# A change to a kernel

A Trainium2 kernel in raw Bass for eight cores. Each change is traced through the code before it is run; then its result is given, and at the end why.

## The inputs

From the reference program:

~~~python
kernel_name = 'mk_seq_postln_d1_jaxref_1024_f1c22a'
~~~

The reference program's inputs, by name, type and shape, before any split over the cores:

~~~text
L0_attn_src: float32 [2, 8192, 1024]
L0_attn_ln1_g: float32 [1024]
L0_attn_ln1_b: float32 [1024]
L0_attn_ln2_g: float32 [1024]
L0_attn_ln2_b: float32 [1024]
L0_attn_W1: float32 [1024, 4096]
L0_attn_b1: float32 [4096]
L0_attn_W2: float32 [4096, 1024]
L0_attn_b2: float32 [1024]
L0_ffn_Wg: float32 [8, 1024]
L0_ffn_bg: float32 [8]
L0_ffn_w1: float32 [8, 2048, 1024]
L0_ffn_w2: float32 [8, 1024, 1024]
~~~

## The kernel

This version passes the check below. Parts that the changes do not touch are left out, as marked.

~~~python
import numpy as np
import ml_dtypes
import concourse.bass as bass
import concourse.mybir as mybir
from concourse.bass_utils import run_bass_kernel_spmd
F32 = mybir.dt.float32
BF16 = mybir.dt.bfloat16
I32 = mybir.dt.int32
U32 = mybir.dt.uint32
AF = mybir.ActivationFunctionType
ALU = mybir.AluOpType
AX = mybir.AxisListType
NCORES = 8
T = 2048
HALO = 256
TH = T + 2 * HALO
D = 1024
DC = 8
H = 16
S = 8192
DFF = 4096
NHC = DFF // 128
NT = T // 128
NKT = TH // 128
NB = NT // 2
NU = NT * 8
E = 8
MDFF = 2048
LN_EPS = 1e-5
CAP = 640
CT = CAP // 128
CH = CAP // 2
CA = 512
NES = 6
LAG = 3
CB = CAP - CA
TA = CA // 128
NSLOT = E * CAP
ROW = 1088
NOS = 5
NXG = 3
HBANK = (4, 5, 0, 1)
BIG = 4096.0
W_CT = 512
W_F = 520
W_S = 528
W_T = 536
PRE = (0, 1, 2, 4, 6)
SBUF_BASE = 16512
SBUF_END = 229376 - 64
class Bump:
    def __init__(self, lo, hi):
        self.at, self.hi = lo, hi
    def take(self, nbytes):
        o = (self.at + 31) // 32 * 32
        self.at = o + nbytes
        assert self.at <= self.hi, (self.at, self.hi)
        return o
class Builder:
# ... lines 60 to 62 left out
        self.te, self.ve, self.se, self.sy, self.ge = nc.tensor, nc.vector, nc.scalar, nc.sync, nc.gpsimd
# ... lines 64 to 79 left out
        self.dve_ffn()
        self.moe()
    def dram(self):
        nc = self.nc
        def ext(name, shape, dt=F32):
            return nc.dram_tensor(name, shape, dt, kind="ExternalInput").ap()
        self.d_srcTB = ext("srcTB", [NKT, 128, DC, 128])
        self.d_srcP = ext("srcP", [TH, D])
        self.d_w1 = ext("w1", [D, DFF])
        self.d_w2 = ext("w2", [DFF, D])
        self.d_b1T = ext("b1T", [128, NHC])
        self.d_rows = ext("rows", [5, D])
        self.d_bg = ext("bg", [1, E])
        self.d_wgT = ext("wgT", [D, E])
        self.d_mw1 = ext("mw1", [E, D, MDFF])
        self.d_mw2 = ext("mw2", [E, D, D])
        self.d_ident = ext("identm", [128, 128], BF16)
# ... lines 97 to 100 left out
        self.d_out = nc.dram_tensor("out", [T, D], F32, kind="ExternalOutput").ap()
        self.d_y = nc.dram_tensor("y_d", [T, D], F32, kind="Internal").ap()
        self.d_acc = nc.dram_tensor("acc_d", [T, D], F32, kind="Internal").ap()
        self.d_pw1 = nc.dram_tensor("pw1_d", [len(PRE), 128, DC, MDFF], BF16, kind="Internal").ap()
        self.d_pw2 = nc.dram_tensor("pw2_d", [len(PRE), 128, DC, D], BF16, kind="Internal").ap()
        self.d_xg = nc.dram_tensor("xg_d", [NSLOT, ROW // 2], I32, kind="Internal").ap()
    def sbuf(self):
        nc = self.nc
        def at(name, shape, dt, off):
            return nc.alloc_sbuf_tensor_at(name, shape, dt, offset=off).ap()
        cb = Bump(SBUF_BASE, SBUF_BASE + 4352)
        def con(name, shape, dt):
            n = int(np.prod(shape[1:])) * (2 if dt == BF16 else 4)
            return at(name, shape, dt, cb.take(n))
        self.IDENT = con("ident_s", [128, 128], BF16)
# ... lines 116 to 124 left out
        self.VONES = con("vones_s", [128, NKT], BF16)
# ... lines 126 to 139 left out
        self.RD = [con(f"rd{k}_s", [128, 6], F32) for k in range(2)]
# ... lines 141 to 160 left out
        RO = W2O + 65536
# ... lines 162 to 167 left out
        self.G1 = at("g1_s", [128, D], F32, g1o)
        self.B1 = at("b1_s", [128, D], F32, b1o)
        self.UBF = at("ubf", [128, D], BF16, nb.take(2048))
        RA = nb.at
        a = Bump(RA, SBUF_END)
        self.SRCB = at("srcb", [128, 7, DC, 128], BF16, a.take(7 * 2048))
        self.VTOK = at("vtok", [128, 7, H, 65], BF16, a.take(7 * 2080))
        self.SF = at("sf", [128, 6, D], F32, a.take(6 * 4096))
        x = Bump(W2O + 49152, W2O + 65536)
        self.ES = at("es", [128, NES, 1280], BF16, x.take(NES * 2560))
        self.TMP = at("tmpa", [128, 2, 384], F32, a.take(2 * 1536))
        self.ONESF = at("onesf_s", [1, 128], F32, a.take(512))
        self.IDENTF = at("identf_s", [128, 128], F32, a.take(512))
        self.UB2 = [self.UBF, at("ubf2", [128, D], BF16, RA)]
        UTO = RA + 7 * 2048 + 7 * 2080 + 4096
# ... lines 183 to 192 left out
        b.at = UTO
# ... lines 194 to 219 left out
        XGR = [at(f"xgs{k}", [128, CT, ROW // 2 - W_CT], I32, r.take(lists)) for k in range(NXG)]
# ... lines 221 to 228 left out
        self.FSG = at("fsg", [128, 512], BF16, f.take(1024))
        self.FO = at("fo", [128, D], F32, f.take(4096))
        self.PS = nc.alloc_psum_tensor("ps", [128, 8, 512], F32).ap()
        self.PSB = self.PS.bitcast(BF16)
    def sems(self):
        sem = self.nc.alloc_semaphore
        self.c_key = [sem(f"c_key{k}") for k in range(7)]
        self.c_row = [sem(f"c_row{k}") for k in range(6)]
        self.c_ident, self.c_const, self.c_ffc, self.c_b2, self.c_g2 = (
            sem("c_" + x) for x in ("ident", "const", "ffc", "b2", "g2"))
        self.c_w1, self.c_w2, self.c_init = sem("c_w1"), sem("c_w2"), sem("c_init")
        self.c_y = [sem(f"c_y{k}") for k in range(3)]
        self.c_u = [sem(f"c_u{k}") for k in range(4)]
        self.p_ub = sem("p_ub")
        self.c_acc = [sem(f"c_acc{k}") for k in range(4)]
        self.c_res = [sem(f"c_res{k}") for k in range(2)]
        self.c_sc = [sem(f"c_sc{k}") for k in range(3)]
        self.c_pw = [sem(f"c_pw{k}") for k in range(len(PRE))]
        self.c_e1 = [sem(f"c_e1{k}") for k in range(2)]
        self.c_e2 = [sem(f"c_e2{k}") for k in range(2)]
        self.c_d1 = [sem(f"c_d1{k}") for k in range(2)]
        self.c_d2 = [sem(f"c_d2{k}") for k in range(2)]
        self.c_xg = [sem(f"c_xg{k}") for k in range(NXG)]
        self.c_za, self.c_xga, self.c_zb, self.c_xgb = (sem("c_" + x) for x in ("za", "xga", "zb", "xgb"))
        self.c_z, self.v_xt = sem("c_z"), sem("v_xt")
        self.c_ga = [sem(f"c_ga{k}") for k in range(8)]
        self.c_gs = [sem(f"c_gs{k}") for k in range(8)]
        self.c_os = [sem(f"c_os{k}") for k in range(NOS)]
        self.v_own = sem("v_own")
        self.t_max, self.v_max = sem("t_max"), sem("v_max")
        self.t_s4, self.t_s, self.s_p, self.v_mask, self.t_pv = (
            sem(x) for x in ("t_s4", "t_s", "s_p", "v_mask", "t_pv"))
        self.v_div, self.v_y, self.p_val = sem("v_div"), sem("v_y"), sem("p_val")
        self.v_var = [sem(f"v_var{k}") for k in range(3)]
        self.p_rs = [sem(f"p_rs{k}") for k in range(3)]
        self.v_u, self.s_ub, self.t_ut, self.s_ut = (sem(x) for x in ("v_u", "s_ub", "t_ut", "s_ut"))
        self.v_hii, self.v_b2, self.p_res = sem("v_hii"), sem("v_b2"), sem("p_res")
        self.t_h, self.s_h, self.t_ff, self.t_q = (sem(x) for x in ("t_h", "s_h", "t_ff", "t_q"))
        self.v_ff, self.v_res, self.v_x = sem("v_ff"), sem("v_res"), sem("v_x")
        self.s_hi, self.v_lo, self.t_hi, self.s_hiT, self.t_gh, self.t_lo, self.s_loT, self.t_g = (
            sem(x) for x in ("s_hi", "v_lo", "t_hi", "s_hiT", "t_gh", "t_lo", "s_loT", "t_g"))
        self.v_df, self.s_ex, self.v_ind, self.t_cnt, self.v_cum, self.v_slot = (
            sem(x) for x in ("v_df", "s_ex", "v_ind", "t_cnt", "v_cum", "v_slot"))
        self.v_flag, self.p_zero = sem("v_flag"), sem("p_zero")
        self.t_gate, self.t_up, self.s_silu, self.v_ab, self.t_o = (
            sem(x) for x in ("t_gate", "t_up", "s_silu", "v_ab", "t_o"))
        self.v_acc, self.v_mvar, self.p_mrs, self.v_out = (sem(x) for x in ("v_acc", "v_mvar", "p_mrs", "v_out"))
    def own(self, ins):
        self.n_own += 1
        ins.then_inc(self.v_own, 1)
        self.ve.wait_ge(self.v_own, self.n_own)
    def preload_set(self, name):
        from concourse.hw_specs import get_activation_tables
        names = list(get_activation_tables(self.nc.m.arch).keys())
        self.se.add_instruction(mybir.InstLoadActFuncSet(
            name=self.nc.get_next_instruction_name(), act_func_set_id=names.index(name),
            ins=[], outs=[]))
    def stats(self, k, src, var_ready):
        ve = self.ve
        ve.bn_stats(self.ST[k][:, 0:6], src[:, 0:512])
        self.own(ve.bn_stats(self.ST[k][:, 6:12], src[:, 512:1024]))
        self.own(ve.bn_aggr(self.MV[k], self.ST[k]))
        ve.tensor_scalar_add(self.VE[k], self.MV[k][:, 1:2], LN_EPS).then_inc(var_ready, 1)
    def rstd(self, k, ready):
        self.ge.tensor_tensor(self.RS[k], self.VE[k], self.MH, ALU.pow).then_inc(ready, 1)
    def sp_attention(self):
        sy = self.sy
        sy.dma_start(out=self.IDENT, in_=self.d_ident).then_inc(self.c_ident, 16)
        sy.dma_start(out=self.VONES, in_=self.d_vones).then_inc(self.c_const, 16)
        sy.dma_start(out=self.TRI, in_=self.d_tri).then_inc(self.c_const, 16)
        for kt in (2, 0):
            sy.wait_ge(self.c_key[kt], 16)
        for kt in range(6):
            self.load_row(kt)
        for kt in (6, 7):
            sy.wait_ge(self.p_val, kt - 5)
            self.load_row(kt)
        for i in range(NT):
            sy.wait_ge(self.v_y, 3 * i + 3)
            sy.dma_start(out=self.d_y[128 * i:128 * i + 128, :],
                         in_=self.SF[:, (i + 2) % 6]).then_inc(self.c_y[i % 3], 16)
            if i == 0:
                for out, in_ in ((self.SUT, self.d_sut), (self.B1T, self.d_b1T), (self.MISC, self.d_misc),
                                 (self.WG, self.d_wgT.rearrange("(c p) e -> p c e", p=128)),
                                 (self.BG, self.d_bg.broadcast_to([128, E])),
                                 (self.G1, self.d_rows[0:1, :].broadcast_to([128, D])),
                                 (self.B1, self.d_rows[1:2, :].broadcast_to([128, D]))):
                    sy.dma_start(out=out, in_=in_).then_inc(self.c_ffc, 16)
            if i + 8 < NKT:
                sy.wait_ge(self.c_y[i % 3], 16 * (i // 3 + 1))
                self.load_row(i + 8)
            if i in (3, 4):
                self.load_u(i - 3)
    def load_row(self, kt):
        self.sy.dma_start(out=self.SF[:, kt % 6],
                          in_=self.d_srcP[128 * kt:128 * kt + 128, :]).then_inc(self.c_row[kt % 6], 16)
    def load_u(self, t):
        sy = self.sy
        sy.wait_ge(self.c_y[t % 3], 16 * (t // 3 + 1))
        sy.dma_start(out=self.U[t % 4], in_=self.d_y[128 * t:128 * t + 128, :]).then_inc(self.c_u[t % 4], 16)
    def pool_attention(self):
        ge = self.ge
        for kt in (2, 0, 1, 3, 4):
            self.load_key(kt)
        ge.wait_ge(self.c_const, 32)
        for kt in range(3):
            self.build_v(kt)
        self.load_key(5)
        for kt in range(3, 5):
            self.build_v(kt)
        self.load_key(6)
        for i in range(NT):
            if i + 5 < NKT:
                if i >= 2:
                    ge.wait_ge(self.t_pv, 8 * (i - 1))
                self.build_v(i + 5)
            if i >= 1 and i + 6 < NKT:
                ge.wait_ge(self.t_s, 8 * i)
                self.load_key(i + 6)
            if i < 12:
                self.load_w(i)
            elif i >= 14:
                self.load_w(i - 2)
            if i == 14:
                for t in (0, 1):
                    ge.wait_ge(self.v_var[0], t + 1)
                    self.rstd(t, self.p_rs[0])
        self.pool_ub()
    def pool_ub(self):
        ge = self.ge
        ge.wait_ge(self.t_s, NU - 8)
        for t in (0, 1):
            ge.wait_ge(self.v_u, t + 1)
            ge.tensor_copy(self.UB2[t], self.U[t]).then_inc(self.p_ub, 1)
    def load_key(self, kt):
        self.ge.dma_start(out=self.SRCB[:, kt % 7], in_=self.d_srcTB[kt]).then_inc(self.c_key[kt % 7], 16)
    def build_v(self, kt):
        ge, sl = self.ge, kt % 7
        ge.wait_ge(self.c_row[kt % 6], 16 * (kt // 6 + 1))
        ge.tensor_copy(self.VTOK[:, sl, :, 64:65], self.VONES[:, kt:kt + 1].unsqueeze(1).broadcast_to([128, H, 1]))
        ge.tensor_copy(self.VTOK[:, sl, :, 0:64],
                       self.SF[:, kt % 6].rearrange("p (h d) -> p h d", h=H)).then_inc(self.p_val, 1)
    def load_w(self, i):
        if i < 8:
            r = self.d_w1.rearrange("(c p) n -> p c n", p=128)
            self.ge.dma_start(out=self.W1[:, i, :], in_=r[:, i, :]).then_inc(self.c_w1, 16)
        else:
            j = 4 * (i - 8)
            r = self.d_w2.rearrange("(c p) n -> p c n", p=128)
            self.ge.dma_start(out=self.W2[:, j:j + 4, :], in_=r[:, j:j + 4, :]).then_inc(self.c_w2, 16)
    def act_attention(self):
        se = self.se
        self.preload_set("exp_and_others")
        se.wait_ge(self.v_max, 4)
        for n in range(NU):
            b0 = 3 * (n % 2)
            se.wait_ge(self.t_s, n + 1)
            if n >= NES:
                se.wait_ge(self.t_pv, n - NES + 1)
            src = bass.AP(self.PS.tensor, self.PS.offset + 512 * b0, [[4096, 128], [896, 2], [1, 640]])
            se.activation(self.ES[:, n % NES, :].rearrange("p (h k) -> p h k", h=2), src, AF.Exp,
                          bias=self.NEGM).then_inc(self.s_p, 1)
        se.wait_ge(self.p_val, NKT)
        for t in (0, 1):
            se.wait_ge(self.t_ut, t + 1)
            se.copy(self.UT[:, :, 128 * t:128 * t + 128],
                    self.PSB[:, t, :].rearrange("p (c n) -> p c n", c=DC)).then_inc(self.s_ut, 1)
    def pe_attention(self):
        te, PS = self.te, self.PS
        for k in range(4):
            te.wait_ge(self.c_key[k], 16)
        te.matmul(PS[:, 0, :], self.SRCB[0:64, 2, 0, :], self.SRCB[0:64, 0:4, 0, :],
                  start=True, stop=True).then_inc(self.t_max, 1)
        te.wait_ge(self.v_max, 2)
        te.matmul(PS[0:1, 1, 0:128], self.MROW, self.IDENTF, is_transpose=True,
                  start=True, stop=True).then_inc(self.t_max, 1)
        te.wait_ge(self.v_max, 3)
        te.matmul(PS[:, 1, 0:1], self.ONESF, self.MROW[0:1, :], start=True, stop=True).then_inc(self.t_max, 1)
        te.wait_ge(self.v_max, 4)
        for n in range(NU + LAG):
            if n < NU:
                self.pe_scores(n)
            if n >= LAG:
                self.pe_values(n - LAG)
            if n - NU in (0, 1):
                t = n - NU
                te.wait_ge(self.s_p, NU - 1)
                te.wait_ge(self.p_ub, t + 1)
                self.pe_turn(t, self.UB2[t], self.t_ut)
    def pe_scores(self, n):
        te, PS = self.te, self.PS
        i, hp = divmod(n, 8)
        b0 = 3 * (n % 2)
        if hp == 0:
            for j in range(5):
                te.wait_ge(self.c_key[(i + j) % 7], 16 * ((i + j) // 7 + 1))
        if n >= 2:
            te.wait_ge(self.s_p, n - 1)
        for x, (j, hf) in enumerate(((4, 0), (1, 1), (0, 0), (2, 1), (1, 0), (3, 1), (2, 0), (4, 1), (3, 0), (0, 1))):
            col = 896 * hf + 128 * j
            if x == 9:
                te.wait_ge(self.t_s4, n + 1)
            mm = te.matmul(PS[:, b0 + col // 512, col % 512:col % 512 + 128],
                           self.SRCB[64 * hf:64 * hf + 64, (i + j) % 7, hp, :],
                           self.SRCB[64 * hf:64 * hf + 64, (i + 2) % 7, hp, :], start=True, stop=True)
            if x == 0:
                mm.then_inc(self.t_s4, 1)
            if x == 9:
                mm.then_inc(self.t_s, 1)
    def pe_values(self, n):
        te, PS = self.te, self.PS
        i, hp = divmod(n, 8)
        g = 3 * i + hp // 3
        if hp == 0:
            te.wait_ge(self.p_val, i + 5)
        if hp % 3 == 0 and g >= 2:
            te.wait_ge(self.v_div, g - 1)
        te.wait_ge(self.v_mask, n + 1)
        for hf in range(2):
            c0 = 65 * (2 * (hp % 3) + hf)
            for j in range(5):
                mm = te.matmul(PS[:, 6 + g % 2, c0:c0 + 65],
                               self.ES[:, n % NES, 640 * hf + 128 * j:640 * hf + 128 * j + 128],
                               self.VTOK[:, (i + j) % 7, 2 * hp + hf, :], start=(j == 0), stop=(j == 4))
        mm.then_inc(self.t_pv, 1)
    def dve_attention(self):
        ve, PS = self.ve, self.PS
        ve.memset(self.ONESF, 1.0)
        ve.memset(self.ONESB, 1.0)
        ve.memset(self.MH, -0.5)
        ve.memzero(self.CZ)
        ve.memset(self.CO, 1.0)
        ve.wait_ge(self.c_ident, 16)
        ve.tensor_copy(self.IDENTF, self.IDENT).then_inc(self.v_max, 1)
        ve.wait_ge(self.t_max, 1)
        ve.tensor_reduce(self.MROW, PS[:, 0, :], AX.X, ALU.max).then_inc(self.v_max, 1)
        ve.wait_ge(self.t_max, 2)
        ve.tensor_reduce(self.MROW[0:1, :], PS[0:1, 1, 0:128], AX.X, ALU.max).then_inc(self.v_max, 1)
        ve.wait_ge(self.t_max, 3)
        ve.tensor_scalar(self.NEGM, PS[:, 1, 0:1], -1.0, 24.0, ALU.mult, ALU.add).then_inc(self.v_max, 1)
        ve.wait_ge(self.c_const, 32)
        for n in range(NU + 4):
            if 1 <= n < NU + 1:
                self.dve_mask(n - 1)
            if n >= 4 and n % 8 in (6, 1, 3):
                self.dve_divide(n - 4)
            if n == NU - 12:
                for t in (0, 1):
                    ve.wait_ge(self.c_u[t], 16)
                    self.stats(t, self.U[t], self.v_var[0])
            if n == NU - 8:
                ve.wait_ge(self.c_ffc, 112)
                self.affine(0)
            if n == NU - 4:
                self.affine(1)
    def dve_mask(self, n):
        tri = self.TRI.unsqueeze(1).broadcast_to([128, 2, 2, 128])
        e = bass.AP(self.ES.tensor, self.ES.offset + (n % NES) * 1280, [[1280 * NES, 128], [640, 2], [512, 2], [1, 128]])
        self.ve.wait_ge(self.s_p, n + 1)
        self.ve.tensor_mul(e, e, tri).then_inc(self.v_mask, 1)
    def dve_divide(self, n):
        ve = self.ve
        i, hp = divmod(n, 8)
        g, h0 = 3 * i + hp // 3, 6 * (hp // 3)
        nh, k = (6 if hp != 7 else 4), (3 * i + hp // 3) % 2
        p = self.PS[:, 6 + k, 0:65 * nh].rearrange("p (h c) -> p h c", c=65)
        ve.wait_ge(self.t_pv, n + 1)
        self.own(ve.reciprocal(self.RD[k][:, 0:nh], p[:, :, 64]))
        tmp = self.TMP[:, k, 0:64 * nh].rearrange("p (h c) -> p h c", c=64)
        ve.tensor_mul(tmp, p[:, :, 0:64],
                      self.RD[k][:, 0:nh].unsqueeze(2).broadcast_to([128, nh, 64])).then_inc(self.v_div, 1)
        ve.wait_ge(self.v_div, g + 1)
        ve.wait_ge(self.c_row[(i + 2) % 6], 16 * ((i + 2) // 6 + 1))
        ve.wait_ge(self.p_val, i + 3)
        y = self.SF[:, (i + 2) % 6, 64 * h0:64 * (h0 + nh)]
        ve.tensor_add(y, y, self.TMP[:, k, 0:64 * nh]).then_inc(self.v_y, 1)
    def affine(self, t):
        ve, k, u = self.ve, t % 2, self.U[t % 4]
        self.own(ve.scalar_tensor_tensor(u, u, self.MV[k][:, 0:1], self.G1, ALU.subtract, ALU.mult))
        ve.wait_ge(self.p_rs[0], t + 1)
        ve.scalar_tensor_tensor(u, u, self.RS[k], self.B1, ALU.mult, ALU.add).then_inc(self.v_u, 1)
    def sp_ffn(self):
        sy = self.sy
        self.attention_done(sy)
        self.rows_stored(sy)
        sy.dma_start(out=self.B2F, in_=self.d_rows[4:5, :].broadcast_to([3, D])).then_inc(self.c_b2, 16)
        for o, r in ((self.G2, 2), (self.B2L, 3)):
            sy.dma_start(out=o, in_=self.d_rows[r:r + 1, :].broadcast_to([128, D])).then_inc(self.c_g2, 16)
        sy.wait_ge(self.t_ut, 2)
        self.load_u(2)
# ... lines 519 to 522 left out
        for b in range(NB):
            if b > 0:
                self.sp_post(2 * b - 1)
                if b + 1 < NB:
                    for t in (2 * b + 2, 2 * b + 3):
# ... lines 528 to 530 left out
                        self.load_u(t)
            if b + 1 == NB:
                self.sp_first()
            self.sp_post(2 * b)
        self.sp_post(NT - 1)
    def attention_done(self, eng):
        eng.wait_ge(self.t_pv, NU)
        eng.wait_ge(self.s_p, NU)
        eng.wait_ge(self.v_y, 3 * NT)
        eng.wait_ge(self.v_u, 2)
    def rows_stored(self, eng):
        for t in range(NT - 3, NT):
            eng.wait_ge(self.c_y[t % 3], 16 * (t // 3 + 1))
    def load_res(self, t):
        self.sy.dma_start(out=self.SB[t % 2], in_=self.d_srcP[HALO + 128 * t:HALO + 128 * t + 128, :]
                          ).then_inc(self.c_res[t % 2], 16)
    def sp_post(self, t):
        sy = self.sy
        sy.wait_ge(self.v_x, t + 1)
        sy.dma_start(out=self.d_acc[128 * t:128 * t + 128, :], in_=self.U[t % 4]).then_inc(self.c_acc[t % 4], 16)
        if t + 2 < NT:
            sy.wait_ge(self.v_res, t + 1)
            self.load_res(t + 2)
    def sp_first(self):
        sy = self.sy
# ... lines 556 to 558 left out
        self.load_xga()
        sy.wait_ge(self.t_h, NB * NHC)
        self.load_za()
        self.sp_w1e(0)
# ... lines 563 to 566 left out
    def pool_ffn(self):
        ge = self.ge
# ... lines 569 to 575 left out
        for b in range(NB):
            if b > 0:
                self.pool_post(2 * b - 1)
                self.scatter(2 * b - 2)
                if b + 1 < NB:
                    self.pool_prep(2 * b + 2)
                self.scatter(2 * b - 1)
                if b + 1 < NB:
                    self.pool_prep(2 * b + 3)
                    for x in range(2):
                        self.precast(n)
                        n += 1
            else:
                self.pool_prep(2)
                self.pool_prep(3)
            if b + 1 == NB:
                self.pool_first()
            self.pool_post(2 * b)
# ... lines 594 to 605 left out
        ge = self.ge
# ... lines 607 to 619 left out
    def gather(self, e, t, rows, last):
        gi = CT * e + t
        self.ge.indirect_dma_start(
            out=self.GA[gi % 8], out_offset=None, in_=rows,
            in_offset=bass.IndirectOffsetOnAxis(ap=self.XG[e][:, t, W_T - W_CT:W_T - W_CT + 1], axis=0),
            bounds_check=last, oob_is_err=False).then_inc(self.c_ga[gi % 8], 16)
    def pool_res(self, t):
        ge = self.ge
        ge.wait_ge(self.c_res[t % 2], 16 * (t // 2 + 1))
        ge.tensor_add(self.SB[t % 2], self.SB[t % 2], self.B2L).then_inc(self.p_res, 1)
    def pool_prep(self, t):
        self.ge.wait_ge(self.v_var[0], t + 1)
        self.rstd(t % 2, self.p_rs[0])
    def pool_post(self, t):
        ge = self.ge
        ge.wait_ge(self.v_var[1], t + 1)
        self.rstd(2 + t % 2, self.p_rs[1])
        ge.wait_ge(self.v_var[2], t + 1)
        self.rstd(2 + t % 2, self.p_rs[2])
        if t + 2 < NT:
            self.pool_res(t + 2)
    def precast(self, n):
        x, part = divmod(n, 6)
        if part < 4:
            lo = 2 * part
            out = self.d_pw1[x][:, lo:lo + 2, :]
            in_ = self.d_mw1[PRE[x]].rearrange("(c p) n -> p c n", p=128)[:, lo:lo + 2, :]
        else:
            lo = 4 * (part - 4)
            out = self.d_pw2[x][:, lo:lo + 4, :]
            in_ = self.d_mw2[PRE[x]].rearrange("(c p) n -> p c n", p=128)[:, lo:lo + 4, :]
        self.ge.dma_start(out=out, in_=in_).then_inc(self.c_pw[x], 16)
    def scatter(self, t):
        ge = self.ge
        ge.wait_ge(self.v_slot, t + 1)
        ge.wait_ge(self.s_hi, t + 1)
        ge.wait_ge(self.c_init, 16)
        for a in range(2):
            ge.indirect_dma_start(
                out=self.d_xg, out_offset=bass.IndirectOffsetOnAxis(ap=self.SI[t % 3][:, a:a + 1], axis=0),
                in_=self.HII[t % 3], in_offset=None, bounds_check=self.r_slot, oob_is_err=False
            ).then_inc(self.c_sc[t % 3], 16)
    def act_ffn(self):
        se = self.se
# ... lines 664 to 701 left out
    def act_cast(self, t):
        se = self.se
        se.wait_ge(self.v_u, t + 1)
        se.wait_ge(self.t_ut, t)
        se.copy(self.UBF, self.U[t % 4]).then_inc(self.s_ub, 1)
    def act_ut(self, t):
        se, c = self.se, 128 * (t % 2)
        se.wait_ge(self.t_ut, t + 1)
        se.copy(self.UT[:, :, c:c + 128],
                self.PSB[:, 3, :].rearrange("p (c n) -> p c n", c=DC)).then_inc(self.s_ut, 1)
    def act_hi(self, t):
        se = self.se
        se.wait_ge(self.v_x, t + 1)
        if t >= 3:
            se.wait_ge(self.c_sc[t % 3], 32 * (t // 3))
        if t % 3 == 1:
            se.wait_ge(self.c_init, 16)
        se.copy(self.HI[t % 3][:, 0:D], self.U[t % 4]).then_inc(self.s_hi, 1)
    def act_hiT(self, t):
        se = self.se
        se.wait_ge(self.t_hi, t + 1)
        if t > 0:
            se.wait_ge(self.t_g, t)
        se.copy(self.HT, self.PSB[:, 3, :].rearrange("p (c n) -> p c n", c=DC)).then_inc(self.s_hiT, 1)
    def act_loT(self, t):
        se = self.se
        se.wait_ge(self.t_lo, t + 1)
        se.wait_ge(self.t_gh, t + 1)
        se.copy(self.HT, self.PSB[:, 3, :].rearrange("p (c n) -> p c n", c=DC)).then_inc(self.s_loT, 1)
    def act_gate(self, t):
        self.se.wait_ge(self.v_df, t + 1)
        self.se.activation(self.G["ex"], self.G["df"], AF.Tanh, scale=0.5).then_inc(self.s_ex, 1)
# ... lines 734 to 749 left out
    def act_silu_a(self, j):
        se = self.se
        se.wait_ge(self.t_gate, j + 1)
        if j >= 2:
            se.wait_ge(self.v_ab, j - 1)
        se.activation(self.SG[j % 2][:, 0:CA], self.PS[:, j % 2, :], AF.Silu).then_inc(self.s_silu, 1)
    def pe_ffn(self):
        te, PS = self.te, self.PS
# ... lines 758 to 817 left out
    def pe_turn(self, bank, src, done):
        for dc in range(DC):
            mm = self.te.matmul(self.PSB[:, bank, 128 * dc:128 * dc + 128], src[:, 128 * dc:128 * dc + 128], self.IDENT,
                                is_transpose=True, start=True, stop=True)
        mm.then_inc(done, 1)
    def pe_hi(self, t):
        te = self.te
        te.wait_ge(self.s_hi, t + 1)
        if t > 0:
            te.wait_ge(self.s_loT, t)
        if t + 2 < NT:
            te.wait_ge(self.s_ut, min(t // 2 * 2 + 4, NT))
        self.pe_turn(3, self.HI[t % 3], self.t_hi)
    def pe_lo(self, t):
        te = self.te
        te.wait_ge(self.s_hiT, t + 1)
        if t > 0:
            te.wait_ge(self.v_cum, t)
        for dc in range(DC):
            mm = te.matmul(self.PS[:, 2, 0:16], self.HT[:, dc, :], self.WGC[:, dc, :], start=(dc == 0), stop=False)
        mm.then_inc(self.t_gh, 1)
        te.wait_ge(self.v_lo, t + 1)
        self.pe_turn(3, self.LO, self.t_lo)
    def pe_gate(self, t):
        te = self.te
        te.wait_ge(self.s_loT, t + 1)
        for dc in range(DC):
            mm = te.matmul(self.PS[:, 2, 0:8], self.HT[:, dc, :], self.WGC[:, dc, 0:8], start=False,
                           stop=(dc == DC - 1))
        mm.then_inc(self.t_g, 1)
    def pe_count(self, t):
        te = self.te
        te.wait_ge(self.v_ind, t + 1)
        te.matmul(self.PS[:, 2, 16:24], self.SUT, self.G["ind"], start=True, stop=True)
        te.matmul(self.PS[:, 2, 24:32], self.ONESB, self.G["ind"], start=False, stop=True,
                  skip_group_check=True).then_inc(self.t_cnt, 1)
    def pe_first(self):
        te, PS = self.te, self.PS
        pa, pb = NT - 2, NT - 1
        self.wait_w1(0)
        te.wait_ge(self.v_xt, TA)
        te.wait_ge(self.s_h, NB * NHC)
        te.wait_ge(self.v_ff, pa + 1)
        for j in range(DC):
# ... lines 862 to 894 left out
    def pe_rows(self, e, t, bank, n0):
        te = self.te
        for f in range(DC):
            te.wait_ge(self.v_ab, n0 + f + 1)
            for hf in range(2):
                mm = te.matmul(self.PS[:, bank + hf, :], self.AB[:, f, 128 * t:128 * t + 128],
                               self.W2E[e % 2][:, f, 512 * hf:512 * hf + 512], start=(f == 0), stop=(f == DC - 1))
        mm.then_inc(self.t_o, 1)
    def dve_ffn(self):
        ve = self.ve
# ... lines 905 to 949 left out
    def dve_prep(self, t):
        self.ve.wait_ge(self.c_u[t % 4], 16 * (t // 4 + 1))
        self.stats(t % 2, self.U[t % 4], self.v_var[0])
        self.affine(t)
    def dve_post(self, t):
        ve = self.ve
# ... lines 956 to 990 left out
    def dve_ab_a(self, j):
        ve = self.ve
        ve.wait_ge(self.s_silu, j + 1)
        ve.wait_ge(self.t_up, j + 1)
        ve.tensor_mul(self.AB[:, j, 0:CA], self.SG[j % 2][:, 0:CA], self.PS[:, 4 + j % 2, :]).then_inc(self.v_ab, 1)
    def dve_lo(self, t):
        ve = self.ve
        ve.wait_ge(self.s_hi, t + 1)
        if t > 0:
            ve.wait_ge(self.t_lo, t)
        ve.tensor_sub(self.LO, self.U[t % 4], self.HI[t % 3][:, 0:D]).then_inc(self.v_lo, 1)
    def dve_turn(self, out, z, m):
        self.ve.transpose(
            out[:, :, 128 * m:128 * m + 128].rearrange("p j (g b) -> p g j b", b=32),
            z[:, 4 * m:4 * m + 4, :].rearrange("p g (j b) -> p g j b", b=32)).then_inc(self.v_xt, 1)
    def dve_gate(self, t):
        ve, g, PS = self.ve, self.G, self.PS
# ... lines 1008 to 1017 left out
        ve.tensor_tensor(g["mm"][:, 0:1], g["ixf"][:, 0:1], g["ixf"][:, 1:2], ALU.min)
        self.own(ve.tensor_tensor(g["mm"][:, 1:2], g["ixf"][:, 0:1], g["ixf"][:, 1:2], ALU.max))
# ... lines 1020 to 1026 left out
        else:
            ve.wait_ge(self.v_hii, 1 if t % 3 == 0 else 4)
        ve.tensor_scalar(hii[:, W_F:W_F + 16].rearrange("p (a e) -> p a e", a=2), g["ohm"],
                         self.MISC[:, 32 + t:33 + t], BIG, ALU.mult, ALU.add)
# ... lines 1031 to 1038 left out
        ve, g, PS = self.ve, self.G, self.PS
        ve.wait_ge(self.t_cnt, t + 1)
        self.own(ve.tensor_add(g["sl"], PS[:, 2, 16:24], self.BASEC))
# ... lines 1042 to 1050 left out
    def moe(self):
        nc, ve, g = self.nc, self.ve, self.G
        ve.wait_ge(self.v_cum, NT)
        ve.wait_ge(self.v_slot, NT)
        self.own(ve.tensor_sub(g["sl"], self.BASEC, self.MISC[:, 24:32]))
        self.own(ve.tensor_tensor(g["sl"][:, 0:1], g["sl"][:, 0:1], self.CNTA, ALU.max))
        self.own(ve.tensor_reduce(g["df"], g["sl"], AX.X, ALU.max))
        ve.tensor_scalar(self.FLAG, g["df"], float(CAP), None, ALU.is_gt).then_inc(self.v_flag, 1)
        for eng in (self.te, ve, self.se, self.sy, self.ge):
            eng.wait_ge(self.v_flag, 1)
        over = nc.values_load(self.FLAG[0:1, 0:1], min_val=0, max_val=1,
                              skip_runtime_bounds_check_because="written as 0 or 1 by is_gt")
# ... lines 1063 to 1071 left out
        with nc.Else():
# ... lines 1073 to 1076 left out
            self.dve_experts()
    def ffn_done(self, eng):
        eng.wait_ge(self.t_ff, NT)
        eng.wait_ge(self.v_cum, NT)
        eng.wait_ge(self.s_loT, NT)
        for k in range(3):
            eng.wait_ge(self.c_sc[k], 32 * len(range(k, NT, 3)))
        for k in range(4):
            eng.wait_ge(self.c_acc[k], 4 * NT)
    def rows_scattered(self, eng):
        for k in range(3):
            eng.wait_ge(self.c_sc[k], 32 * len(range(k, NT, 3)))
    def acc_stored(self, eng):
        for k in range(4):
            eng.wait_ge(self.c_acc[k], 4 * NT)
    def sp_w1e(self, e):
        x = PRE.index(e)
        self.sy.wait_ge(self.c_pw[x], 96)
        self.sy.dma_start(out=self.W1E[e % 2], in_=self.d_pw1[x]).then_inc(self.c_e1[e % 2], 16)
    def sp_w1e_part(self, e, lo, hi):
        x = PRE.index(e)
        self.sy.wait_ge(self.c_pw[x], 96)
        self.sy.dma_start(out=self.W1E[e % 2][:, lo:hi, :], in_=self.d_pw1[x][:, lo:hi, :]
                          ).then_inc(self.c_e1[e % 2], 16)
    def sp_w2e(self, e):
        self.sy.dma_start(out=self.W2E[e % 2], in_=self.d_pw2[PRE.index(e)]).then_inc(self.c_e2[e % 2], 16)
    def sp_experts(self):
        sy = self.sy
# ... lines 1105 to 1127 left out
    def load_xga(self):
        self.sy.dma_start(
            out=self.XG0[:, 0:TA, :], in_=self.d_xg[0:CA, W_CT:].rearrange("(t p) c -> p t c", p=128)
        ).then_inc(self.c_xga, 16)
    def load_za(self):
        for q in range(4):
            self.sy.dma_start(
                out=self.Z0A[32 * q:32 * q + 32],
                in_=self.d_xg.bitcast(BF16)[0:CA, 256 * q:256 * q + 256].rearrange("(g b) x -> b g x", b=32)
            ).then_inc(self.c_za, 16)
    def load_zb(self):
        for q in range(4):
            self.sy.dma_start(
                out=self.Z0B[32 * q:32 * q + 32],
                in_=self.d_xg.bitcast(BF16)[CA:CAP, 256 * q:256 * q + 256].rearrange("(g b) x -> b g x", b=32)
            ).then_inc(self.c_zb, 16)
    def load_z(self, e):
        for q in range(4):
            self.sy.dma_start(
                out=self.Z[32 * q:32 * q + 32],
                in_=self.d_xg.bitcast(BF16)[CAP * e:CAP * e + CAP, 256 * q:256 * q + 256]
                .rearrange("(g b) x -> b g x", b=32)).then_inc(self.c_z, 16)
    def load_xgb(self):
        self.sy.dma_start(
            out=self.XG0[:, TA:CT, :], in_=self.d_xg[CA:CAP, W_CT:].rearrange("(t p) c -> p t c", p=128)
        ).then_inc(self.c_xgb, 16)
    def load_xg(self, e):
        self.sy.dma_start(
            out=self.XG[e], in_=self.d_xg[CAP * e:CAP * e + CAP, W_CT:].rearrange("(t p) c -> p t c", p=128)
        ).then_inc(self.c_xg[e % NXG], 16)
    def pool_experts(self):
        ge = self.ge
# ... lines 1160 to 1204 left out
    def pool_out(self, gi):
        ge, (e, t) = self.ge, divmod(gi, CT)
        ge.wait_ge(self.v_out, gi + 1)
        ge.indirect_dma_start(
            out=self.d_out,
            out_offset=bass.IndirectOffsetOnAxis(ap=self.XG[e][:, t, W_S - W_CT + e:W_S - W_CT + e + 1], axis=0),
            in_=self.OS[gi % NOS], in_offset=None, bounds_check=self.r_tok, oob_is_err=False
        ).then_inc(self.c_os[gi % NOS], 16)
    def pe_experts(self):
        te, PS = self.te, self.PS
# ... lines 1215 to 1278 left out
    def wait_w1(self, e):
        if e == 1:
            self.te.wait_ge(self.c_e1[1], 32)
        elif e in PRE:
            self.te.wait_ge(self.c_e1[e % 2], 16 * len([x for x in PRE if x <= e and x % 2 == e % 2]))
        else:
            self.te.wait_ge(self.c_d1[e % 2], 64 * len([x for x in range(e + 1) if x not in PRE and x % 2 == e % 2]))
    def wait_w2(self, e):
        if e in PRE:
            self.te.wait_ge(self.c_e2[e % 2], 16 * len([x for x in PRE if x <= e and x % 2 == e % 2]))
        else:
            self.te.wait_ge(self.c_d2[e % 2], 16 * len([x for x in range(e + 1) if x not in PRE and x % 2 == e % 2]))
    def act_experts(self):
        se = self.se
# ... lines 1293 to 1309 left out
        ve, PS = self.ve, self.PS
# ... lines 1311 to 1365 left out
    def dve_rows(self, e, t, bank):
        ve, gi = self.ve, CT * e + t
        ga = self.GA[gi % 8]
        ve.wait_ge(self.t_o, gi + 1)
        ve.wait_ge(self.c_ga[gi % 8], 16 * (gi // 8 + 1))
        ve.scalar_tensor_tensor(
            ga, self.PS[:, bank:bank + 2, :].rearrange("p b n -> p (b n)"),
            self.XG[e].bitcast(F32)[:, t, e:e + 1], ga, ALU.mult, ALU.add).then_inc(self.v_acc, 1)
    def dve_stats(self, gi):
        self.ve.wait_ge(self.v_acc, gi + 1)
        self.stats(gi % 4, self.GA[gi % 8], self.v_mvar)
    def dve_out(self, gi):
        ve, q = self.ve, gi % 4
        ve.wait_ge(self.p_mrs, gi + 1)
        if gi >= NOS:
            ve.wait_ge(self.c_os[gi % NOS], 16 * (gi // NOS))
        ve.tensor_scalar(self.OS[gi % NOS], self.GA[gi % 8], self.MV[q][:, 0:1], self.RS[q],
                         ALU.subtract, ALU.mult).then_inc(self.v_out, 1)
    def sem_dense(self):
        sem = self.nc.alloc_semaphore
        self.f_ld, self.f_st = sem("f_ld"), sem("f_st")
        self.f_tx, self.f_sx, self.f_th, self.f_ss, self.f_va, self.f_to, self.f_vy = (
            sem(x) for x in ("f_tx", "f_sx", "f_th", "f_ss", "f_va", "f_to", "f_vy"))
        self.f_var, self.f_rs, self.f_vo = sem("f_var"), sem("f_rs"), sem("f_vo")
    def pool_dense(self):
        ge = self.ge
# ... lines 1392 to 1434 left out
        te, PS = self.te, self.PS
# ... lines 1436 to 1469 left out
    def act_dense(self):
        se = self.se
        self.ffn_done(se)
        for c in range(4):
            for t in range(4):
                se.wait_ge(self.f_tx, 4 * c + t + 1)
                se.copy(self.FXT[:, :, 128 * t:128 * t + 128],
                        self.PSB[:, 0, :].rearrange("p (c n) -> p c n", c=DC)).then_inc(self.f_sx, 1)
            for e in range(E):
                for j in range(DC):
# ... lines 1480 to 1485 left out
        ve, PS = self.ve, self.PS
# ... lines 1487 to 1510 left out
    def sp_dense(self):
        sy = self.sy
        self.ffn_done(sy)
        for n in range(16):
            sy.wait_ge(self.f_vo, n + 1)
            sy.dma_start(out=self.d_out[128 * n:128 * n + 128, :], in_=self.FO).then_inc(self.f_st, 16)
        sy.wait_ge(self.f_st, 256)
_NC_CACHE = {}
def get_nc():
    if "nc" not in _NC_CACHE:
        _NC_CACHE["nc"] = Builder().nc
    return _NC_CACHE["nc"]
def make_inputs(core, X):
    bf = ml_dtypes.bfloat16
    b, t0 = core // 4, 2048 * (core % 4)
    src = np.asarray(X["L0_attn_src"][b], np.float32)
    pad = np.zeros((TH, D), np.float32)
    lo, hi = max(0, t0 - HALO), min(S, t0 + T + HALO)
    pad[lo - (t0 - HALO):hi - (t0 - HALO)] = src[lo:hi]
    srcTB = np.ascontiguousarray(pad.reshape(NKT, 128, DC, 128).transpose(0, 3, 2, 1))
    inside = (np.arange(TH) + t0 - HALO >= 0) & (np.arange(TH) + t0 - HALO < S)
    vones = inside.reshape(NKT, 128).T.astype(np.float32).astype(bf)
    k = np.arange(128)[:, None]
    q = np.arange(128)[None, :]
    tri = np.stack([(k >= q), (k <= q)], axis=1).astype(np.float32).astype(bf)
    misc = np.zeros((128, 48), np.float32)
    misc[:, 0:16] = np.tile(np.arange(8), 2)[None, :]
    misc[0:3, 16:19] = np.eye(3)
    misc[:, 24:32] = (np.arange(8) * CAP)[None, :]
    misc[:, 32:48] = np.arange(16)[None, :] * 128 + np.arange(128)[:, None] - BIG
    f = lambda n: np.asarray(X[n], np.float32)
    return {
        "srcTB": srcTB,
        "srcP": pad,
        "w1": np.ascontiguousarray(f("L0_attn_W1")),
        "w2": np.ascontiguousarray(f("L0_attn_W2")),
        "b1T": np.ascontiguousarray(f("L0_attn_b1").reshape(NHC, 128).T),
        "rows": np.stack([f("L0_attn_ln1_g"), f("L0_attn_ln1_b"), f("L0_attn_ln2_g"), f("L0_attn_ln2_b"),
                          f("L0_attn_b2")]),
        "bg": f("L0_ffn_bg").reshape(1, E),
        "wgT": np.ascontiguousarray(f("L0_ffn_Wg").T),
        "mw1": np.ascontiguousarray(f("L0_ffn_w1").transpose(0, 2, 1).reshape(E, 4, DC, 32, MDFF)
# ... lines 1553 to 1560 left out
def kernel(**inputs):
    nc = get_nc()
    in_maps = [make_inputs(c, inputs) for c in range(NCORES)]
    res = run_bass_kernel_spmd(nc, in_maps, core_ids=list(range(NCORES)))
    out = np.empty((2, S, D), np.float32)
    for c in range(NCORES):
        b, t0 = c // 4, 2048 * (c % 4)
        out[b, t0:t0 + T] = np.asarray(res.results[c]["out"])
    return out
~~~

## The check

Each version is built for the chip and then run in the instruction-level simulator with its race detector on. The run must end, and the outputs must be finite and agree with the reference within bounds. A version can fail by a data race, a semaphore race, a deadlock, NaN or inf, wrong values, a read of memory that it has not written, or a refusal by the build. The simulator fills memory that was never written with NaN and refuses most reads of bytes that still belong to an earlier tile.

## Change 1, to the kernel above

~~~diff
--- before.py
+++ after.py
@@ -24,6 +24,7 @@
 NKT = TH // 128
 NB = NT // 2
 NU = NT * 8
+NKEY = 8 * (NKT - 5)
 E = 8
 MDFF = 2048
 LN_EPS = 1e-5
@@ -83,7 +84,6 @@
         nc = self.nc
         def ext(name, shape, dt=F32):
             return nc.dram_tensor(name, shape, dt, kind="ExternalInput").ap()
-        self.d_srcTB = ext("srcTB", [NKT, 128, DC, 128])
         self.d_srcP = ext("srcP", [TH, D])
         self.d_w1 = ext("w1", [D, DFF])
         self.d_w2 = ext("w2", [DFF, D])
@@ -171,7 +171,7 @@
         RA = nb.at
         a = Bump(RA, SBUF_END)
         self.SRCB = at("srcb", [128, 7, DC, 128], BF16, a.take(7 * 2048))
-        self.VTOK = at("vtok", [128, 7, H, 65], BF16, a.take(7 * 2080))
+        self.VTOK = at("vtok", [128, 7, DC, 130], BF16, a.take(7 * 2080))
         self.SF = at("sf", [128, 6, D], F32, a.take(6 * 4096))
         x = Bump(W2O + 49152, W2O + 65536)
         self.ES = at("es", [128, NES, 1280], BF16, x.take(NES * 2560))
@@ -232,7 +232,8 @@
         self.PSB = self.PS.bitcast(BF16)
     def sems(self):
         sem = self.nc.alloc_semaphore
-        self.c_key = [sem(f"c_key{k}") for k in range(7)]
+        self.t_k0, self.s_k0, self.v_k0, self.v_kt = (
+            sem(x) for x in ("t_k0", "s_k0", "v_k0", "v_kt"))
         self.c_row = [sem(f"c_row{k}") for k in range(6)]
         self.c_ident, self.c_const, self.c_ffc, self.c_b2, self.c_g2 = (
             sem("c_" + x) for x in ("ident", "const", "ffc", "b2", "g2"))
@@ -296,15 +297,13 @@
         sy.dma_start(out=self.IDENT, in_=self.d_ident).then_inc(self.c_ident, 16)
         sy.dma_start(out=self.VONES, in_=self.d_vones).then_inc(self.c_const, 16)
         sy.dma_start(out=self.TRI, in_=self.d_tri).then_inc(self.c_const, 16)
-        for kt in (2, 0):
-            sy.wait_ge(self.c_key[kt], 16)
         for kt in range(6):
             self.load_row(kt)
         for kt in (6, 7):
             sy.wait_ge(self.p_val, kt - 5)
             self.load_row(kt)
         for i in range(NT):
-            sy.wait_ge(self.v_y, 3 * i + 3)
+            sy.wait_ge(self.v_y, 4 * i + 4)
             sy.dma_start(out=self.d_y[128 * i:128 * i + 128, :],
                          in_=self.SF[:, (i + 2) % 6]).then_inc(self.c_y[i % 3], 16)
             if i == 0:
@@ -328,23 +327,14 @@
         sy.dma_start(out=self.U[t % 4], in_=self.d_y[128 * t:128 * t + 128, :]).then_inc(self.c_u[t % 4], 16)
     def pool_attention(self):
         ge = self.ge
-        for kt in (2, 0, 1, 3, 4):
-            self.load_key(kt)
         ge.wait_ge(self.c_const, 32)
-        for kt in range(3):
+        for kt in range(6):
             self.build_v(kt)
-        self.load_key(5)
-        for kt in range(3, 5):
-            self.build_v(kt)
-        self.load_key(6)
         for i in range(NT):
-            if i + 5 < NKT:
-                if i >= 2:
-                    ge.wait_ge(self.t_pv, 8 * (i - 1))
-                self.build_v(i + 5)
-            if i >= 1 and i + 6 < NKT:
-                ge.wait_ge(self.t_s, 8 * i)
-                self.load_key(i + 6)
+            if i + 6 < NKT:
+                if i >= 1:
+                    ge.wait_ge(self.t_pv, 8 * i)
+                self.build_v(i + 6)
             if i < 12:
                 self.load_w(i)
             elif i >= 14:
@@ -360,14 +350,13 @@
         for t in (0, 1):
             ge.wait_ge(self.v_u, t + 1)
             ge.tensor_copy(self.UB2[t], self.U[t]).then_inc(self.p_ub, 1)
-    def load_key(self, kt):
-        self.ge.dma_start(out=self.SRCB[:, kt % 7], in_=self.d_srcTB[kt]).then_inc(self.c_key[kt % 7], 16)
     def build_v(self, kt):
         ge, sl = self.ge, kt % 7
         ge.wait_ge(self.c_row[kt % 6], 16 * (kt // 6 + 1))
-        ge.tensor_copy(self.VTOK[:, sl, :, 64:65], self.VONES[:, kt:kt + 1].unsqueeze(1).broadcast_to([128, H, 1]))
-        ge.tensor_copy(self.VTOK[:, sl, :, 0:64],
-                       self.SF[:, kt % 6].rearrange("p (h d) -> p h d", h=H)).then_inc(self.p_val, 1)
+        ge.tensor_copy(self.VTOK[:, sl, :, 0:130:129],
+                       self.VONES[:, kt:kt + 1].unsqueeze(1).broadcast_to([128, DC, 2]))
+        ge.tensor_copy(self.VTOK[:, sl, :, 1:129],
+                       self.SF[:, kt % 6].rearrange("p (c n) -> p c n", c=DC)).then_inc(self.p_val, 1)
     def load_w(self, i):
         if i < 8:
             r = self.d_w1.rearrange("(c p) n -> p c n", p=128)
@@ -379,6 +368,9 @@
     def act_attention(self):
         se = self.se
         self.preload_set("exp_and_others")
+        for kt in (0, 2, 4):
+            se.wait_ge(self.t_k0, kt + 1)
+            se.copy(self.SRCB[:, kt], self.PSB[:, 2 + kt, :].rearrange("p (c n) -> p c n", c=DC)).then_inc(self.s_k0, 1)
         se.wait_ge(self.v_max, 4)
         for n in range(NU):
             b0 = 3 * (n % 2)
@@ -395,8 +387,15 @@
                     self.PSB[:, t, :].rearrange("p (c n) -> p c n", c=DC)).then_inc(self.s_ut, 1)
     def pe_attention(self):
         te, PS = self.te, self.PS
-        for k in range(4):
-            te.wait_ge(self.c_key[k], 16)
+        te.wait_ge(self.c_ident, 16)
+        for kt in range(5):
+            te.wait_ge(self.p_val, kt + 1)
+            for hp in range(DC):
+                mm = te.matmul(self.PSB[:, 2 + kt, 128 * hp:128 * hp + 128], self.VTOK[:, kt, hp, 1:129],
+                               self.IDENT, is_transpose=True, start=True, stop=True)
+            mm.then_inc(self.t_k0, 1)
+        te.wait_ge(self.s_k0, 2)
+        te.wait_ge(self.v_k0, 2)
         te.matmul(PS[:, 0, :], self.SRCB[0:64, 2, 0, :], self.SRCB[0:64, 0:4, 0, :],
                   start=True, stop=True).then_inc(self.t_max, 1)
         te.wait_ge(self.v_max, 2)
@@ -419,11 +418,12 @@
         te, PS = self.te, self.PS
         i, hp = divmod(n, 8)
         b0 = 3 * (n % 2)
-        if hp == 0:
-            for j in range(5):
-                te.wait_ge(self.c_key[(i + j) % 7], 16 * ((i + j) // 7 + 1))
+        if n == 0:
+            te.wait_ge(self.s_k0, 3)
         if n >= 2:
             te.wait_ge(self.s_p, n - 1)
+        if 8 <= n < NKEY + 8 and hp % 2 == 0:
+            te.wait_ge(self.v_kt, (n - 8) // 2 + 1)
         for x, (j, hf) in enumerate(((4, 0), (1, 1), (0, 0), (2, 1), (1, 0), (3, 1), (2, 0), (4, 1), (3, 0), (0, 1))):
             col = 896 * hf + 128 * j
             if x == 9:
@@ -438,18 +438,26 @@
     def pe_values(self, n):
         te, PS = self.te, self.PS
         i, hp = divmod(n, 8)
-        g = 3 * i + hp // 3
+        g = n // 2
         if hp == 0:
             te.wait_ge(self.p_val, i + 5)
-        if hp % 3 == 0 and g >= 2:
+        if hp % 2 == 0 and g >= 2:
             te.wait_ge(self.v_div, g - 1)
+            te.wait_ge(self.v_kt, min(g - 1, NKEY // 2))
+        if n < NKEY:
+            kt = i + 5
+            if hp == 0:
+                te.wait_ge(self.p_val, kt + 1)
+            c0 = 520 + 128 * (hp % 2)
+            te.matmul(self.PSB[:, 6 + g % 2, c0:c0 + 128], self.VTOK[:, kt % 7, hp, 1:129], self.IDENT,
+                      is_transpose=True, start=True, stop=True)
         te.wait_ge(self.v_mask, n + 1)
         for hf in range(2):
-            c0 = 65 * (2 * (hp % 3) + hf)
+            c0 = 65 * (2 * (hp % 2) + hf)
             for j in range(5):
                 mm = te.matmul(PS[:, 6 + g % 2, c0:c0 + 65],
                                self.ES[:, n % NES, 640 * hf + 128 * j:640 * hf + 128 * j + 128],
-                               self.VTOK[:, (i + j) % 7, 2 * hp + hf, :], start=(j == 0), stop=(j == 4))
+                               self.VTOK[:, (i + j) % 7, hp, 65 * hf:65 * hf + 65], start=(j == 0), stop=(j == 4))
         mm.then_inc(self.t_pv, 1)
     def dve_attention(self):
         ve, PS = self.ve, self.PS
@@ -460,6 +468,10 @@
         ve.memset(self.CO, 1.0)
         ve.wait_ge(self.c_ident, 16)
         ve.tensor_copy(self.IDENTF, self.IDENT).then_inc(self.v_max, 1)
+        for kt in (1, 3):
+            ve.wait_ge(self.t_k0, kt + 1)
+            ve.tensor_copy(self.SRCB[:, kt], self.PSB[:, 2 + kt, :].rearrange("p (c n) -> p c n", c=DC)
+                           ).then_inc(self.v_k0, 1)
         ve.wait_ge(self.t_max, 1)
         ve.tensor_reduce(self.MROW, PS[:, 0, :], AX.X, ALU.max).then_inc(self.v_max, 1)
         ve.wait_ge(self.t_max, 2)
@@ -470,7 +482,7 @@
         for n in range(NU + 4):
             if 1 <= n < NU + 1:
                 self.dve_mask(n - 1)
-            if n >= 4 and n % 8 in (6, 1, 3):
+            if n >= 4 and n % 2 == 1:
                 self.dve_divide(n - 4)
             if n == NU - 12:
                 for t in (0, 1):
@@ -481,6 +493,11 @@
                 self.affine(0)
             if n == NU - 4:
                 self.affine(1)
+    def dve_keys(self, n):
+        i, hp = divmod(n, 8)
+        k = (n // 2) % 2
+        self.ve.tensor_copy(self.SRCB[:, (i + 5) % 7, hp - 1:hp + 1, :],
+                            self.PSB[:, 6 + k, 520:776].rearrange("p (c n) -> p c n", c=2)).then_inc(self.v_kt, 1)
     def dve_mask(self, n):
         tri = self.TRI.unsqueeze(1).broadcast_to([128, 2, 2, 128])
         e = bass.AP(self.ES.tensor, self.ES.offset + (n % NES) * 1280, [[1280 * NES, 128], [640, 2], [512, 2], [1, 128]])
@@ -489,14 +506,17 @@
     def dve_divide(self, n):
         ve = self.ve
         i, hp = divmod(n, 8)
-        g, h0 = 3 * i + hp // 3, 6 * (hp // 3)
-        nh, k = (6 if hp != 7 else 4), (3 * i + hp // 3) % 2
-        p = self.PS[:, 6 + k, 0:65 * nh].rearrange("p (h c) -> p h c", c=65)
+        g, h0 = n // 2, 4 * (hp // 2)
+        nh, k = 4, g % 2
+        p = self.PS[:, 6 + k, 0:65 * nh].rearrange("p (h c) -> p h c", c=130)
+        rd = self.RD[k][:, 0:nh].rearrange("p (h a) -> p h a", a=2)
         ve.wait_ge(self.t_pv, n + 1)
-        self.own(ve.reciprocal(self.RD[k][:, 0:nh], p[:, :, 64]))
-        tmp = self.TMP[:, k, 0:64 * nh].rearrange("p (h c) -> p h c", c=64)
-        ve.tensor_mul(tmp, p[:, :, 0:64],
-                      self.RD[k][:, 0:nh].unsqueeze(2).broadcast_to([128, nh, 64])).then_inc(self.v_div, 1)
+        if n < NKEY:
+            self.dve_keys(n)
+        self.own(ve.reciprocal(rd, p[:, :, 0:130:129]))
+        tmp = self.TMP[:, k, 0:64 * nh].rearrange("p (h a d) -> p h a d", a=2, d=64)
+        ve.tensor_mul(tmp, p[:, :, 1:129].rearrange("p h (a d) -> p h a d", a=2),
+                      rd.unsqueeze(3).broadcast_to([128, nh // 2, 2, 64])).then_inc(self.v_div, 1)
         ve.wait_ge(self.v_div, g + 1)
         ve.wait_ge(self.c_row[(i + 2) % 6], 16 * ((i + 2) // 6 + 1))
         ve.wait_ge(self.p_val, i + 3)
@@ -536,7 +556,7 @@
     def attention_done(self, eng):
         eng.wait_ge(self.t_pv, NU)
         eng.wait_ge(self.s_p, NU)
-        eng.wait_ge(self.v_y, 3 * NT)
+        eng.wait_ge(self.v_y, 4 * NT)
         eng.wait_ge(self.v_u, 2)
     def rows_stored(self, eng):
         for t in range(NT - 3, NT):
@@ -582,6 +602,9 @@
                 self.scatter(2 * b - 1)
                 if b + 1 < NB:
                     self.pool_prep(2 * b + 3)
+                self.pool_res(2 * b)
+                self.pool_res(2 * b + 1)
+                if b + 1 < NB:
                     for x in range(2):
                         self.precast(n)
                         n += 1
@@ -636,8 +659,6 @@
         self.rstd(2 + t % 2, self.p_rs[1])
         ge.wait_ge(self.v_var[2], t + 1)
         self.rstd(2 + t % 2, self.p_rs[2])
-        if t + 2 < NT:
-            self.pool_res(t + 2)
     def precast(self, n):
         x, part = divmod(n, 6)
         if part < 4:
@@ -1527,7 +1548,6 @@
     pad = np.zeros((TH, D), np.float32)
     lo, hi = max(0, t0 - HALO), min(S, t0 + T + HALO)
     pad[lo - (t0 - HALO):hi - (t0 - HALO)] = src[lo:hi]
-    srcTB = np.ascontiguousarray(pad.reshape(NKT, 128, DC, 128).transpose(0, 3, 2, 1))
     inside = (np.arange(TH) + t0 - HALO >= 0) & (np.arange(TH) + t0 - HALO < S)
     vones = inside.reshape(NKT, 128).T.astype(np.float32).astype(bf)
     k = np.arange(128)[:, None]
@@ -1540,7 +1560,6 @@
     misc[:, 32:48] = np.arange(16)[None, :] * 128 + np.arange(128)[:, None] - BIG
     f = lambda n: np.asarray(X[n], np.float32)
     return {
-        "srcTB": srcTB,
         "srcP": pad,
         "w1": np.ascontiguousarray(f("L0_attn_W1")),
         "w2": np.ascontiguousarray(f("L0_attn_W2")),
~~~

### Trace

1. Hunks in order.
- `NKEY = 8 * (NKT - 5)` = 120, with NKT = 20 and NU = 128.
- `d_srcTB` and its host array go.
- `VTOK` becomes [128, 7, 8, 130], still 7*2080 bytes.
- The `c_key` semaphores go; `t_k0`, `s_k0`, `v_k0`, `v_kt` come.
- SP drops its key waits, and `v_y` now counts 4 per block.
- Pool drops the key loads, builds six V tiles ahead, and waits `t_pv` 8*i.
- `build_v` writes ones at columns 0 and 129 and data at 1:129.
- ACT, PE and DVE gain a prologue that transposes tiles 0-4 through banks 2-6.
- `pe_scores` waits on `v_kt`.
- `pe_values` uses pairs of hp and transposes tile i+5 into banks 6/7.
- `dve_keys` is new; `dve_divide` handles 4 heads.
- `pool_res` moves out of `pool_post` into the loop body.

2. Layout. Does the new V layout match the divide? A chunk hp holds [one, 64 values, 64 values, one]. Head hf=0 reads columns 0:65 with its denominator first; hf=1 reads 65:130 with it last. Output starts at `65 * (2 * (hp % 2) + hf)`, so each hp has 130 columns. `p[:, :, 0:130:129]` picks 0 and 129, and `1:129` splits into 2 x 64. Products go to TMP 0:256 of 384, in head order, and `h0 = 4 * (hp // 2)` gives 0, 4, 8, 12. RD uses 4 of 6 columns. Layouts agree.

3. Key content. The old host array was [kt, d, chunk, token]. `matmul(PSB, VTOK[.., hp, 1:129], IDENT, is_transpose=True)` gives [d, token] per chunk, in the form `pe_turn` uses. Input and output are both bf16. The operand starts at an odd element, 2 bytes off a word; the Trainium skill's SBUF operand rule requires element-size alignment only, so that is legal. The PSUM output starts at 520*2 = 1040 bytes, a multiple of 4, with unit step and 128 elements, so the paired transpose writes fill aligned words.

4. Prologue. PE waits `c_ident` and `p_val` kt+1, and writes banks 2,3,4,5,6. ACT drains 2,4,6 on `t_k0` 1,3,5; DVE drains 3,5 on 2,4. No bank is shared by two engines at once. The max matmul reads SRCB slots 0-3: `s_k0` >= 2 covers 0 and 2, `v_k0` >= 2 covers 1 and 3. Scores 0 write banks 0-2 and wait `s_k0` 3, which also frees bank 6 for values 0. Scores 1 write banks 3-5, freed by the earlier `v_k0` and `s_k0` waits. Pool's first six builds wait only on rows 0-5, which SP loads freely, so nothing circular appears.

5. Do transposes harm sums in banks 6/7? Values occupy fp32 columns 0:260; transposes occupy bf16 520:776, which is fp32 260:388. They do not overlap. Each transpose precedes its hp's accumulation groups; the hp-odd transpose follows hp-even's groups, already at `stop=(j == 4)`. `first_mm` clears bits over the bank, not data, by the skill's PSUM page, and no group is open then. Data survive until DVE reads.

6. Bank reuse. Group g=2 (n=4) waits `v_div` >= 1 and `v_kt` >= 1. `v_div` is on the multiply, the last value read, after an owned reciprocal; `v_kt` covers the key copy. Middle: g=31 waits 30 and 30. Last: g=63 waits `v_div` 62 and `v_kt` min(62, 60) = 60, the total. Sound.

7. Key timing. n=8 waits `v_kt` 1, from `dve_keys(1)`: slot 5, chunks 0:2, exactly tile 5 for j=4. n=10 waits 2. n=126 waits (118)//2+1 = 60, from `dve_keys(119)` = i 14, tile 19, slot 5. Is there a cycle? `dve_divide(119)` runs at DVE iteration 123 after mask 122, which needs scores 122 and values 119; both are issued by PE before scores 126. At n=8, DVE iteration 5 needs scores 4 and values 1, both earlier. A value group starting at m needs divide m-3, after mask m, whose scores were already issued. No cycle.

8. SRCB overwrite. `dve_keys` at block i writes slot (i+5)%7, formerly tile i-2, last read by scores of block i-2. DVE waits `t_pv` n+1, an in-order PE completion well after those scores. For slot 0 at i=2, ACT's initial write is ordered through `s_k0` and then PE. UB2[1] shares slot 0 at RA: tile 14 is last used by block 14, and `pool_ub` waits `t_s` 120, the end of that block. Closed.

9. VTOK and rows. Build i+6 overwrites slot (i-1)%7 after `t_pv` 8i, the end of block i-1. At i=0 slot 6 is fresh. PE block i needs `p_val` i+6, built at Pool step i-1 after `t_pv` 8(i-1). Row i+5 is loaded at SP step i-3 after `v_y` 4(i-3)+4; all earlier blocks, so no loop. The last build is 19 at i=13 after `t_pv` 104. SP's load into SF (i+2)%6 follows `v_y`, whose add waited `p_val` i+3. Divides run for n=5..131 odd, giving 64 = 4*16, matching `attention_done`.

10. DVE tail: iteration 116 stats, 120 affine waiting `p_rs[0]`. Pool reaches i=14 after `t_pv` 104, independent of that affine. `UT` still waits `p_val` 20. This closes.

11. `pool_res` move. Tiles 2..15 come from b=1..7, in the same order; tiles 0 and 1 must come from the left-out start of `pool_ffn`. `pool_res(2b+1)` needs `load_res(2b+1)`, issued in `sp_post(2b-1)` after `v_x` and `v_res` 2b. For b=7 that is `sp_post(13)`, before `sp_first`. Is it too late for DVE? It still precedes `pool_post(2b)`, and everything Pool waits for before it already preceded `pool_post(2b)` in the old order. The `p_res` wait sits in unprinted `dve_post` or `dve_ffn`; the printed lines show no cycle.

12. Removed waits: the `c_key` waits guarded SRCB fills, now replaced by `s_k0`, `v_k0`, `v_kt`. Broadcast and step-129 operands have at most three free dims, on Pool in SBUF and on DVE with one PSUM tensor input. No printed leftover uses `c_key`.

13. Weighing: no fault was found. The riskiest access is the key transpose beside live sums in banks 6/7, closed by `te.wait_ge(self.v_div, g - 1)` and the column split at 260. Left-out readers of `v_y` or `p_res` leave some doubt. The forecast is a pass.

Verdict before the run: it passes the check (chance of passing: 83 in 100).

### Result

The version passed the check.

## Why change 1 passed

A near version failed with a data race:

~~~text
PsumBankConflict: PSUM bank conflict (core 0): DVE READ(ps) and the earlier PE WRITE(ps) both use PSUM bank 1, partitions 0-31, and nothing orders them: the earlier instruction is PE instruction #45 and engine DVE is only synchronized with PE instructions through #44.
Prior Instruction I-795 :  PE Matmult out=[dt.float32@ps_set+512:[[4096, 128], [1, 128]]] in=[dt.bfloat16@srcb_108_set+2048:[[7168, 64], [1, 128]], dt.bfloat16@srcb_108_set+4096:[[7168, 64], [1, 128]]] start_tensor_calc=True stop_tensor_calc=True tile_size=(64, 128) tile_position=(0, 0)  update:S[t_s4]++1
[cut]
~~~

From that version to this one (the hunks that bear on the fault; 3 others are left out):

~~~diff
--- before.py
+++ after.py
@@ -423,11 +423,6 @@
         if n >= 2:
             te.wait_ge(self.s_p, n - 1)
-            te.wait_ge(self.v_kt, min(n - 1, NKEY))
-        if n < NKEY:
-            kt = i + 5
-            if hp == 0:
-                te.wait_ge(self.p_val, kt + 1)
-            te.matmul(self.PSB[:, b0 + 1, 256:384], self.VTOK[:, kt % 7, hp, 1:129], self.IDENT,
-                      is_transpose=True, start=True, stop=True).then_inc(self.t_kt, 1)
+        if 8 <= n < NKEY + 8 and hp % 2 == 0:
+            te.wait_ge(self.v_kt, (n - 8) // 2 + 1)
         for x, (j, hf) in enumerate(((4, 0), (1, 1), (0, 0), (2, 1), (1, 0), (3, 1), (2, 0), (4, 1), (3, 0), (0, 1))):
             col = 896 * hf + 128 * j
@@ -444,12 +439,20 @@
         te, PS = self.te, self.PS
         i, hp = divmod(n, 8)
-        g = 3 * i + hp // 3
+        g = n // 2
         if hp == 0:
             te.wait_ge(self.p_val, i + 5)
-        if hp % 3 == 0 and g >= 2:
+        if hp % 2 == 0 and g >= 2:
             te.wait_ge(self.v_div, g - 1)
+            te.wait_ge(self.v_kt, min(g - 1, NKEY // 2))
+        if n < NKEY:
+            kt = i + 5
+            if hp == 0:
+                te.wait_ge(self.p_val, kt + 1)
+            c0 = 520 + 128 * (hp % 2)
+            te.matmul(self.PSB[:, 6 + g % 2, c0:c0 + 128], self.VTOK[:, kt % 7, hp, 1:129], self.IDENT,
+                      is_transpose=True, start=True, stop=True)
         te.wait_ge(self.v_mask, n + 1)
         for hf in range(2):
-            c0 = 65 * (2 * (hp % 3) + hf)
+            c0 = 65 * (2 * (hp % 2) + hf)
             for j in range(5):
                 mm = te.matmul(PS[:, 6 + g % 2, c0:c0 + 65],
@@ -478,9 +481,7 @@
         ve.wait_ge(self.c_const, 32)
         for n in range(NU + 4):
-            if n < NKEY:
-                self.dve_key(n)
             if 1 <= n < NU + 1:
                 self.dve_mask(n - 1)
-            if n >= 4 and n % 8 in (6, 1, 3):
+            if n >= 4 and n % 2 == 1:
                 self.dve_divide(n - 4)
             if n == NU - 12:
@@ -493,9 +494,9 @@
             if n == NU - 4:
                 self.affine(1)
-    def dve_key(self, n):
+    def dve_keys(self, n):
         i, hp = divmod(n, 8)
-        self.ve.wait_ge(self.t_kt, n + 1)
-        self.ve.tensor_copy(self.SRCB[:, (i + 5) % 7, hp, :], self.PSB[:, 3 * (n % 2) + 1, 256:384]
-                            ).then_inc(self.v_kt, 1)
+        k = (n // 2) % 2
+        self.ve.tensor_copy(self.SRCB[:, (i + 5) % 7, hp - 1:hp + 1, :],
+                            self.PSB[:, 6 + k, 520:776].rearrange("p (c n) -> p c n", c=2)).then_inc(self.v_kt, 1)
     def dve_mask(self, n):
         tri = self.TRI.unsqueeze(1).broadcast_to([128, 2, 2, 128])
@@ -506,9 +507,11 @@
         ve = self.ve
         i, hp = divmod(n, 8)
-        g, h0 = 3 * i + hp // 3, 6 * (hp // 3)
-        nh, k = (6 if hp != 7 else 4), (3 * i + hp // 3) % 2
+        g, h0 = n // 2, 4 * (hp // 2)
+        nh, k = 4, g % 2
         p = self.PS[:, 6 + k, 0:65 * nh].rearrange("p (h c) -> p h c", c=130)
         rd = self.RD[k][:, 0:nh].rearrange("p (h a) -> p h a", a=2)
         ve.wait_ge(self.t_pv, n + 1)
+        if n < NKEY:
+            self.dve_keys(n)
         self.own(ve.reciprocal(rd, p[:, :, 0:130:129]))
         tmp = self.TMP[:, k, 0:64 * nh].rearrange("p (h a d) -> p h a d", a=2, d=64)
~~~

The easiest break was a bank shared between a key transpose that DVE drains and other TensorE writes. The Trainium skill's PSUM page forbids two engines on one bank and quadrant at the same time, whatever the columns; the message applies that rule.

In the near version the transpose went to `PSB[:, b0 + 1, 256:384]` and raised `t_kt`. The score matmuls followed at once into the same bank. The message shows it: output at `ps_set+512` with `t_s4` is the first n = 0 score (x = 0, j = 4), at `col` 512, hence bank 1. DVE was synchronized through PE #44, likely that transpose (40 prologue transposes, 3 for the maximum, then it); #45 is the score. The message does not print the DVE instruction; likely it is the `dve_key(0)` copy.

Here the transpose shares bank `6 + g % 2` with the pair's values. DVE copies only after `ve.wait_ge(self.t_pv, n + 1)` for odd n, raised by the pair's last matmul. TensorE returns to that bank at group g + 2, after `te.wait_ge(self.v_div, g - 1)` and `te.wait_ge(self.v_kt, min(g - 1, NKEY // 2))`, by then covering the copy and divide of group g. Meanwhile TensorE writes the other value bank. The pass says nothing about a chip run (not run).

The trace in hindsight. Step 6 decided it: its reuse counts (1 at g = 2, 30 at g = 31, 62 and 60 at g = 63) recount correctly. It left out the other half, the `t_pv` wait that holds DVE off until the pair's last write; step 8 used that wait only for SRCB.

Step 4 is false in "wait only on rows 0-5": the builds also sit behind `ge.wait_ge(self.c_const, 32)`, which SP's first loads meet. Step 13 credits "the column split at 260", which protects data but not against a bank conflict.

Steps 11 and 13 rested partly on left-out lines of `pool_ffn`, `dve_post` and `dve_ffn`; the pass settles the doubts over `v_y` and `p_res` for this check.

To carry over. When a PSUM scratch result is moved into a bank another engine drains, check by bank rather than column that the drain waits for the last TensorE write there, and that the next TensorE write there waits for the drain.
